# Score tiles paired so that one exponential covers a step, with the PSUM banks of scores and steady fills reassigned

A Trainium2 kernel in raw Bass, reviewed for correctness before it was run.

## The reference

~~~python
import numpy as np
import jax
import jax.numpy as jnp
def _softmax(x, axis=-1):
    return jax.nn.softmax(x, axis=axis)
def _gelu(x):
    return jax.nn.gelu(x, approximate=True)
def _silu(x):
    return jax.nn.silu(x)
def _sigmoid(x):
    return jax.nn.sigmoid(x)
def _layernorm(x, axis=-1, eps=1e-5):
    m = jnp.mean(x, axis=axis, keepdims=True)
    v = jnp.var(x, axis=axis, keepdims=True)
    return (x - m) / jnp.sqrt(v + eps)
def _scatter_add(tgt, idx, src, axis=0):
    return tgt.at[idx].add(src)
def _segment_sum(src, seg, n):
    return jax.ops.segment_sum(src, seg, n)
kernel_name = 'mk_conv_seq_d1_conv_nhwc512_a6ee92'
def setup_inputs(seed: int = 0):
    np.random.seed(seed)
    _w = jnp.asarray
    def _rec_inputs():
        import jax
        import jax.numpy as jnp
        _gk = jax.random.key(seed)
        x = 7.22e-05 + 1 * jax.random.normal(jax.random.fold_in(_gk, 1), (16, 32, 32, 512), jnp.float32)
        return x
    x = _rec_inputs()
    def _L0_conv_setup():
        import jax, jax.numpy as jnp
        import numpy as np
        N_HEADS = 8
        D_HEAD = 64
        SCALE = D_HEAD ** (-0.5)
        key = jax.random.key(seed)
        k1, k2, k3 = jax.random.split(key, 3)
        B, H, W, C = (16, 32, 32, 512)
        ft = jax.random.normal(k1, (B, H, W, C), dtype=jnp.float32)
        w_qkv = jax.random.normal(k2, (C, N_HEADS * D_HEAD * 3), dtype=jnp.float32) * C ** (-0.5)
        b_qkv = jnp.zeros((N_HEADS * D_HEAD * 3,), dtype=jnp.float32)
        w_out = jax.random.normal(k3, (N_HEADS * D_HEAD, C), dtype=jnp.float32) * (N_HEADS * D_HEAD) ** (-0.5)
        b_out = jnp.zeros((C,), dtype=jnp.float32)
        return {'ft': ft, 'w_qkv': w_qkv, 'b_qkv': b_qkv, 'w_out': w_out, 'b_out': b_out}
    _L0_conv_all = _L0_conv_setup()
    _L0_conv_in = {k: v for k, v in _L0_conv_all.items() if k in ('w_qkv', 'b_qkv', 'w_out', 'b_out', )}
    del _L0_conv_all
    return {
        "x": x,
        "L0_conv_w_qkv": _L0_conv_in["w_qkv"],
        "L0_conv_b_qkv": _L0_conv_in["b_qkv"],
        "L0_conv_w_out": _L0_conv_in["w_out"],
        "L0_conv_b_out": _L0_conv_in["b_out"],
    }
def reference(x, L0_conv_w_qkv, L0_conv_b_qkv, L0_conv_w_out, L0_conv_b_out):
    import jax
    import jax.numpy as jnp
    def _L0_conv_ref(ft, w_qkv, b_qkv, w_out, b_out):
        import jax, jax.numpy as jnp
        import numpy as np
        N_HEADS = 8
        D_HEAD = 64
        SCALE = D_HEAD ** (-0.5)
        B, H, W, C = ft.shape
        N = H * W
        x = ft.reshape(B, N, C)
        qkv = x @ w_qkv + b_qkv
        qkv = qkv.reshape(B, N, N_HEADS, 3 * D_HEAD)
        q, k, v = jnp.split(qkv, 3, axis=-1)
        attn = jnp.einsum('bxhd,byhd->bxyh', q, k) * SCALE
        attn = jax.nn.softmax(attn, axis=2)
        res = jnp.einsum('bxyh,byhd->bxhd', attn, v)
        res = res.reshape(B, N, N_HEADS * D_HEAD)
        res = res @ w_out + b_out
        res = res + x
        return res.reshape(B, H, W, C)
    def _gn(v, G=32, eps=1e-5):
        B_, H_, W_, C_ = v.shape
        g = v.reshape(B_, H_, W_, G, C_ // G)
        m = jnp.mean(g, axis=(1, 2, 4), keepdims=True)
        s = jnp.var(g, axis=(1, 2, 4), keepdims=True)
        return ((g - m) / jnp.sqrt(s + eps)).reshape(v.shape)
    def _ln_c(v, eps=1e-6):
        m = jnp.mean(v, axis=-1, keepdims=True)
        s = jnp.var(v, axis=-1, keepdims=True)
        return (v - m) / jnp.sqrt(s + eps)
    def _ln_t(v, eps=1e-5):
        m = jnp.mean(v, axis=-1, keepdims=True)
        s = jnp.var(v, axis=-1, keepdims=True)
        return (v - m) / jnp.sqrt(s + eps)
    def _to_tokens(v):
        B_, H_, W_, C_ = v.shape
        return v.reshape(B_, H_ * W_, C_)
    def _from_tokens(t, like):
        return t.reshape(like.shape)
    x = _L0_conv_ref(x, L0_conv_w_qkv, L0_conv_b_qkv, L0_conv_w_out, L0_conv_b_out)
    return x
_drawn_inputs = setup_inputs
def setup_inputs(seed=0):
    import zlib
    import numpy as np
    out = dict(_drawn_inputs(seed))
    spreads = {'L0_conv_b_qkv': (0.0, 0.1), 'L0_conv_b_out': (0.0, 0.1)}
    factors = {}
    for name, (base, spread) in spreads.items():
        noise = np.random.default_rng([zlib.crc32(name.encode()), seed]).standard_normal(out[name].shape)
        drawn = base * np.exp(spread * noise) if base else spread * noise
        out[name] = jnp.asarray(drawn.astype(out[name].dtype))
    for name, factor in factors.items():
        out[name] = (out[name] * factor).astype(out[name].dtype)
    return out
~~~

## The kernel before

This version passed the check below.

~~~python
import math
from contextlib import ExitStack
import concourse.bass as bass
from concourse import mybir
P = 128
BATCH, HEIGHT, WIDTH, CH = 16, 32, 32, 512
TOKENS = HEIGHT * WIDTH
HEADS, DIM = 8, 64
SCALE = DIM ** -0.5
PROB_BIAS = 8 * math.log(2)
QKV = 3 * DIM
TOKEN_TILES = TOKENS // P
CH_TILES = CH // P
HALF = 512
HALVES = TOKENS // HALF
Q_TILES = HALF // P
UNITS = HEADS * HALVES
STEPS_PER_UNIT = 4
STEPS = UNITS * STEPS_PER_UNIT
KEYS_PER_STEP = TOKENS // STEPS_PER_UNIT // P
X_SLOTS, Y_SLOTS, P_SLOTS = 4, 4, 3
SCORE_BANKS = (0, 1, 2, 7)
PV_BANK = 6
V_WIDTH = 2 * DIM + 2
PV_W = DIM + 1
FIRST_SLOT = -5
LAST_SLOT = STEPS + 1
MAX_TILES = (((0, 1), (2,)), ((3, 4), ()), ((5, 6), (7,)), ((), ()))
MAX_TILES_OF_UNIT = {0: (((0, 1), ()), ((2, 3), ()), ((4, 5), ()), ((6, 7), ())),
                     1: (((0, 1), ()), ((2, 3), ()), ((4, 5), (6,)), ((7,), ()))}
def max_tiles_of_slot(s, late=False):
    unit, slot = divmod(s + 5, STEPS_PER_UNIT)
    if not 0 <= unit < UNITS:
        return []
    tiles = MAX_TILES_OF_UNIT.get(unit, MAX_TILES)
    return [("row_max", unit, n // 2, n % 2) for n in tiles[slot][late]]
def shift_unit_of_slot(s):
    unit, rest = divmod(s + 2, Q_TILES)
    return unit if rest == 0 and 0 <= unit < UNITS else None
TERMS = 3 * CH_TILES
QK_PARTS = ({-5: (0, 1), -4: (1, 4), -3: (4, 8), -2: (8, TERMS)}, {0: (0, 6), 1: (6, TERMS)})
V_OF_SLOT = {-5: (4,), -4: (5,), -3: (6,), -2: (7,)}
def fills_of_slot(s):
    parts = [(("v", t), 0, TERMS) for t in V_OF_SLOT.get(s, ())]
    for h in range(1, HEADS):
        begin = 8 * (h - 1)
        for half in range(2):
            if s - begin in QK_PARTS[half]:
                parts.append((("qk", h, half), *QK_PARTS[half][s - begin]))
    tail = {STEPS - 2: (("o_transpose", 0), ("o_transpose", 1)),
            STEPS - 1: (("project", 0), ("o_transpose", 2)),
            STEPS: (("project", 1), ("o_transpose", 3), ("project", 2))}
    return parts + [(w, 0, TERMS) for w in tail.get(s, ())]
def completed_in_slot(s):
    return [w for w, _, last in fills_of_slot(s) if last == TERMS]
def is_first_half(w):
    return w[0] == "qk" and w[2] == 0
def consumed_in_slot(s):
    return ([w for w in completed_in_slot(s - 1) if is_first_half(w)]
            + [w for w in completed_in_slot(s) if not is_first_half(w)])
def high_parts_in_slot(s):
    parts = [(w, "k") for w in completed_in_slot(s - 1) if is_first_half(w)]
    for w in completed_in_slot(s):
        parts.append((w, "q" if is_first_half(w) else "qk"))
    return parts
def named(*names):
    kinds = {"T": ("x_transpose",), "V": ("v",), "Q": ("qk", 0)}
    return [(*kinds[name[0]], int(name[1])) for name in names]
BEFORE = named("T0", "T1", "T2", "T3", "V0", "T4", "T5", "Q0", "T6", "T7", "V1", "V2", "Q1", "V3")
AFTER = [("o_transpose", 4), ("project", 3), ("o_transpose", 5), ("project", 4), ("o_transpose", 6),
         ("project", 5), ("o_transpose", 7), ("project", 6), ("project", 7)]
SLOTS = range(FIRST_SLOT, LAST_SLOT + 1)
MAX_ORDER = []
for _s in SLOTS:
    MAX_ORDER += max_tiles_of_slot(_s) + max_tiles_of_slot(_s, late=True)
    if shift_unit_of_slot(_s) is not None:
        MAX_ORDER.append(("shift", shift_unit_of_slot(_s)))
MAX_AT = {w: n for n, w in enumerate(MAX_ORDER)}
MAXES = len(MAX_ORDER)
FILL_ORDER = BEFORE + [w for _s in SLOTS for w, _, last in fills_of_slot(_s) if last == TERMS] + AFTER
FILL_AT = {w: n for n, w in enumerate(FILL_ORDER)}
FILLS = len(FILL_ORDER)
assert FILL_ORDER == BEFORE + [w for _s in SLOTS for w in consumed_in_slot(_s)] + AFTER
HI_ORDER = [w for w in FILL_ORDER if w[0] != "project"]
HI_AT = {w: n for n, w in enumerate(HI_ORDER)}
HIS = len(HI_ORDER)
def fill_banks():
    banks, after = {}, 0
    for n, w in enumerate(FILL_ORDER):
        if w[0] in ("o_transpose", "project"):
            banks[w] = (3, 4, 5)[after % 3]
            after += 1
        elif w[0] == "qk" and w[1] > 0:
            banks[w] = 3
        elif w in BEFORE:
            banks[w] = (6, 7, 0, 1, 2, 3)[n % 6]
        else:
            banks[w] = 6 + w[1] % 2
    return banks
FILL_BANK = fill_banks()
def last_in_bank(w):
    before = [u for u in FILL_ORDER[:FILL_AT[w]] if FILL_BANK[u] == FILL_BANK[w]]
    return before[-1] if before else None
POOL_STEPS = (0, 2, 3, 4, 6, 7)
LAST_UNIT_POOL_STEPS = (STEPS - 4, STEPS - 2)
def on_pool(s):
    if s >= STEPS - STEPS_PER_UNIT:
        return s in LAST_UNIT_POOL_STEPS
    return s % (HALVES * STEPS_PER_UNIT) in POOL_STEPS
def low_parts(s):
    return sum(on_pool(t) == on_pool(s) for t in range(s + 1))
LOW_PARTS = {who: sum(on_pool(t) == who for t in range(STEPS)) for who in (False, True)}
def signals(batch, per_batch, n):
    return batch * per_batch + n
def signals_led(batch, per_batch, n):
    return batch * per_batch + n + 1
def attention_block(nc: bass.Bass, x, w_qkv, b_qkv, w_out, b_out, out):
    f32, f32r, f16 = mybir.dt.float32, mybir.dt.float32r, mybir.dt.float16
    ALU, ACT, AX = mybir.AluOpType, mybir.ActivationFunctionType, mybir.AxisListType
    assert MAXES % 2 == 0
    x_tok = x.rearrange("b h w c -> b (h w) c")
    out_tok = out.rearrange("b h w c -> b (h w) c")
    with ExitStack() as ctx:
        def sb(name, shape, dt):
            return ctx.enter_context(nc.sbuf_tensor(name, shape, dt))
        def sem(name):
            return ctx.enter_context(nc.semaphore(name))
        wqkv_hi = sb("wqkv_hi", [P, CH_TILES, HEADS * QKV], f32r)
        wqkv_lo = sb("wqkv_lo", [P, CH_TILES, HEADS * QKV], f32r)
        wout_hi = sb("wout_hi", [P, CH_TILES, CH], f32r)
        wout_lo = sb("wout_lo", [P, CH_TILES, CH], f32r)
        xT_hi = sb("xT_hi", [P, CH_TILES, TOKENS], f32r)
        xT_lo = sb("xT_lo", [P, CH_TILES, TOKENS], f32r)
        x_in = sb("x_in", [P, X_SLOTS, CH], f32)
        o_heads = sb("o_heads", [P, TOKEN_TILES, CH], f32)
        v_parts = sb("v_parts", [P, TOKEN_TILES, HEADS, V_WIDTH], f16)
        k_lo_hi = sb("k_lo_hi", [P, 2, TOKENS], f32r)
        k_shift = sb("k_shift", [P, 2, TOKENS], f32r)
        q_hi_hi = sb("q_hi_hi", [P, 2, TOKENS], f32r)
        q_shift = sb("q_shift", [P, 2, TOKENS], f32r)
        p_full = sb("p_full", [P, 2, KEYS_PER_STEP, HALF], f32)
        p_hi = sb("p_hi", [P, P_SLOTS, KEYS_PER_STEP, HALF], f16)
        p_lo = sb("p_lo", [P, P_SLOTS, KEYS_PER_STEP, HALF], f16)
        y_tile = sb("y_tile", [P, Y_SLOTS, CH], f32)
        identity = sb("identity", [P, P], f32)
        qk_bias = sb("qk_bias", [P, HEADS], f32)
        v_bias = sb("v_bias", [P, CH_TILES], f32)
        out_bias = sb("out_bias", [P, CH], f32)
        minus_block = sb("minus_block", [Q_TILES, Q_TILES, P], f32)
        max_parts = sb("max_parts", [P, 2, Q_TILES, 2], f32)
        row_max = sb("row_max", [P, 2, Q_TILES], f32)
        prob_bias = sb("prob_bias", [P, 1], f32)
        inv_sum = sb("inv_sum", [P, Q_TILES], f32)
        stage = o_heads
        zeros = p_full[:, 0, 0, 0:P]
        bias_hi, bias_lo = k_lo_hi[:, 0, 0:CH], k_lo_hi[:, 1, 0:CH]
        psum = ctx.enter_context(nc.psum_tensor("psum", [P, 8, HALF], f32))
        pv = psum[:, PV_BANK, 0:Q_TILES * PV_W].rearrange("p (t e) -> p t e", e=PV_W)
        def max_bank(w):
            return psum[:, 4 + MAX_AT[w] % 2, :]
        def fill_bank(w):
            return psum[:, FILL_BANK[w], :]
        def score_bank(tile):
            return psum[:, SCORE_BANKS[tile % len(SCORE_BANKS)], :]
        weights_in = sem("weights_in")
        consts_in = sem("consts_in")
        w_hi_done = sem("w_hi_done")
        w_lo_done = sem("w_lo_done")
        bias_product = sem("bias_product")
        bias_ready = sem("bias_ready")
        consts_ready = sem("consts_ready")
        fixed_ready = sem("fixed_ready")
        x_loaded = [sem(f"x_loaded{k}") for k in range(X_SLOTS)]
        y_loaded = [sem(f"y_loaded{k}") for k in range(Y_SLOTS)]
        y_stored = [sem(f"y_stored{k}") for k in range(Y_SLOTS)]
        y_biased = sem("y_biased")
        fill_ready = sem("fill_ready")
        fill_done = sem("fill_done")
        hi_done = sem("hi_done")
        max_tile_ready = sem("max_tile_ready")
        max_tile_done = sem("max_tile_done")
        k_shift_ready = [sem(f"k_shift_ready{k}") for k in range(HALVES)]
        q_hi_hi_ready = [sem(f"q_hi_hi_ready{k}") for k in range(HALVES)]
        scores_ready = sem("scores_ready")
        exp_done = sem("exp_done")
        p_lo_ready = [sem(f"p_lo_ready{k}") for k in range(2)]
        DVE, POOL = False, True
        pv_done = sem("pv_done")
        max_ready = sem("max_ready")
        inv_ready = sem("inv_ready")
        o_ready = sem("o_ready")
        zeroed = sem("zeroed")
        block = ctx.enter_context(nc.Block())
        def score_tiles(step):
            return [KEYS_PER_STEP * step + n for n in range(KEYS_PER_STEP)]
        def key_tile(step, n):
            return KEYS_PER_STEP * (step % STEPS_PER_UNIT) + n
        @block.sync
        def _(sp):
            for k in range(Y_SLOTS):
                sp.sem_inc(y_stored[k])
            w_view = w_qkv.rearrange("(c p) n -> p c n", p=P)
            wo_view = w_out.rearrange("(c p) n -> p c n", p=P)
            for c in range(CH_TILES):
                for n in range(2):
                    sp.dma_start(stage[:, 2 * c + n, :], w_view[:, c, n * HALF:(n + 1) * HALF]).then_inc(weights_in, 16)
            with nc.allow_non_contiguous_dma(reason="biases, once"):
                sp.dma_start(qk_bias[:, :], b_qkv.rearrange("(h e) -> e h", e=QKV)[0:P, :]).then_inc(consts_in, 16)
                for parity in range(2):
                    sp.dma_start(v_bias[parity * DIM:(parity + 1) * DIM, :],
                                 b_qkv.rearrange("(c h e) -> h e c", h=2, e=QKV)[parity, 2 * DIM:QKV, :]).then_inc(consts_in, 16)
            sp.dma_start(out_bias[:, :], b_out.rearrange("(o n) -> o n", o=1).broadcast_to([P, CH])).then_inc(consts_in, 16)
            for t in range(X_SLOTS):
                sp.dma_start(x_in[:, t, :], x_tok[0, t * P:(t + 1) * P, :]).then_inc(x_loaded[t], 16)
            sp.wait_ge(w_lo_done, 8)
            for c in range(CH_TILES):
                sp.dma_start(stage[:, c, :], w_view[:, c, 2 * HALF:3 * HALF]).then_inc(weights_in, 16)
                sp.dma_start(stage[:, 4 + c, :], wo_view[:, c, :]).then_inc(weights_in, 16)
            def batch(i, last):
                def copy_hi(h):
                    for half in range(HALVES):
                        cols = slice(half * HALF, (half + 1) * HALF)
                        sp.wait_ge(hi_done, signals(i, HIS, HI_AT["qk", h, half] + 1))
                        sp.dma_start(k_shift[DIM:P, h % 2, cols].bitcast(f32),
                                     k_lo_hi[DIM:P, h % 2, cols].bitcast(f32)).then_inc(k_shift_ready[half], 16)
                        sp.dma_start(q_hi_hi[DIM:P, h % 2, cols].bitcast(f32),
                                     q_hi_hi[0:DIM, h % 2, cols].bitcast(f32)).then_inc(q_hi_hi_ready[half], 16)
                def y_load(t):
                    sp.dma_start(y_tile[:, t % Y_SLOTS, :], x_tok[i, t * P:(t + 1) * P, :]).then_inc(y_loaded[t % Y_SLOTS], 16)
                for t in range(X_SLOTS, TOKEN_TILES):
                    sp.wait_ge(fill_ready, signals(i, FILLS, FILL_AT["x_transpose", t - X_SLOTS] + 1))
                    sp.dma_start(x_in[:, t % X_SLOTS, :], x_tok[i, t * P:(t + 1) * P, :]).then_inc(x_loaded[t % X_SLOTS], 16)
                for k in range(Y_SLOTS):
                    sp.wait_ge(y_stored[k], signals_led(i, 32, 0))
                copy_hi(0)
                for t in range(Y_SLOTS):
                    y_load(t)
                if not last:
                    for t in range(X_SLOTS):
                        sp.wait_ge(fill_ready, signals(i, FILLS, FILL_AT["x_transpose", t + X_SLOTS] + 1))
                        sp.dma_start(x_in[:, t, :], x_tok[i + 1, t * P:(t + 1) * P, :]).then_inc(x_loaded[t], 16)
                for h in range(1, HEADS):
                    copy_hi(h)
                for t in range(TOKEN_TILES):
                    sp.wait_ge(fill_done, signals_led(i, FILLS, FILL_AT["project", t] + 1))
                    sp.dma_start(out_tok[i, t * P:(t + 1) * P, :], y_tile[:, t % Y_SLOTS, :]).then_inc(y_stored[t % Y_SLOTS], 16)
                    if t + Y_SLOTS < TOKEN_TILES:
                        sp.wait_ge(y_stored[t % Y_SLOTS], signals_led(i, 32, 16))
                        y_load(t + Y_SLOTS)
            with sp.Fori(0, BATCH - 1) as i:
                batch(i, False)
            batch(BATCH - 1, True)
            for k in range(Y_SLOTS):
                sp.wait_ge(y_stored[k], signals_led(BATCH, 32, 0))
        @block.gpsimd
        def _(pool):
            nc.gpsimd.memset(identity[:, :], 0.0).then_inc(consts_ready, 1)
            nc.gpsimd.memset(minus_block[:, :, :], 0.0).then_inc(consts_ready, 1)
            pool.wait_ge(consts_ready, 2)
            nc.gpsimd.affine_select(out=identity[:, :], in_=identity[:, :], compare_op=ALU.not_equal, fill=1.0,
                                    base=0, pattern=[[-1, P]], channel_multiplier=1).then_inc(consts_ready, 1)
            nc.gpsimd.affine_select(out=minus_block[:, :, :], in_=minus_block[:, :, :], compare_op=ALU.not_equal,
                                    fill=-1.0, base=0, pattern=[[-1, Q_TILES], [0, P]],
                                    channel_multiplier=1).then_inc(consts_ready, 1)
            pool.wait_ge(bias_ready, 1)
            pool.sem_inc(p_lo_ready[POOL])
            with pool.Fori(0, BATCH) as i:
                def step_lo(s):
                    pool.wait_ge(exp_done, signals_led(i, KEYS_PER_STEP * STEPS, score_tiles(s)[-1] + 1))
                    pool.wait_ge(pv_done, signals_led(i, STEPS, max(s + 1 - P_SLOTS, 0)))
                    nc.gpsimd.tensor_tensor(p_lo[:, s % P_SLOTS, :, :], p_full[:, s % 2, :, :],
                                            p_hi[:, s % P_SLOTS, :, :], ALU.subtract).then_inc(p_lo_ready[POOL], 1)
                def y_bias(t):
                    pool.wait_ge(y_loaded[t % Y_SLOTS], signals(i, 32, 16 * (t // Y_SLOTS + 1)))
                    nc.gpsimd.tensor_tensor(y_tile[:, t % Y_SLOTS, :], y_tile[:, t % Y_SLOTS, :], out_bias[:, :],
                                            ALU.add).then_inc(y_biased, 1)
                for s in range(0, LAST_SLOT + 1):
                    if s < STEPS and on_pool(s):
                        step_lo(s)
                    if s % STEPS_PER_UNIT == 2 and s // STEPS_PER_UNIT < Y_SLOTS:
                        y_bias(s // STEPS_PER_UNIT)
                for t in range(Y_SLOTS, TOKEN_TILES):
                    y_bias(t)
        @block.tensor
        def _(pe):
            pe.wait_ge(consts_ready, 4)
            pe.wait_ge(w_lo_done, 2 * TOKEN_TILES + CH_TILES)
            pe.wait_ge(fixed_ready, 1)
            for c in range(CH_TILES):
                cols = slice(c * P, (c + 1) * P)
                nc.tensor.matmul(psum[:, 5, :], bias_hi[:, cols], wout_hi[:, c, :], start=c == 0, stop=False)
                nc.tensor.matmul(psum[:, 5, :], bias_hi[:, cols], wout_lo[:, c, :], start=False, stop=False)
                last = nc.tensor.matmul(psum[:, 5, :], bias_lo[:, cols], wout_hi[:, c, :], start=False,
                                        stop=c == CH_TILES - 1)
            last.then_inc(bias_product, 1)
            pe.sem_inc(pv_done)
            with pe.Fori(0, BATCH) as i:
                def claim_fill(w):
                    before = last_in_bank(w)
                    if before is None and FILL_BANK[w] in SCORE_BANKS:
                        pe.wait_ge(exp_done, signals_led(i, KEYS_PER_STEP * STEPS, 0))
                    if before is not None:
                        pe.wait_ge(fill_done, signals_led(i, FILLS, FILL_AT[before] + 1))
                    elif FILL_BANK[w] == 3:
                        pe.wait_ge(fill_done, signals_led(i, FILLS, 0))
                    if before is None and FILL_BANK[w] == PV_BANK:
                        pe.wait_ge(o_ready, signals_led(i, UNITS, 0))
                    if before is None and FILL_BANK[w] in (4, 5):
                        pe.wait_ge(max_tile_done, signals_led(i, MAXES, MAXES))
                    return fill_bank(w)
                def claim_max(w):
                    n = MAX_AT[w]
                    if n < 2:
                        pe.wait_ge(fill_done, signals_led(i, FILLS, 0))
                    else:
                        pe.wait_ge(max_tile_done, signals_led(i, MAXES, n - 1))
                    return max_bank(w)
                def three_terms(a_hi, a_lo, b_hi, b_lo):
                    return [pair for c in range(CH_TILES) for pair in
                            ((a_hi(c), b_hi(c)), (a_hi(c), b_lo(c)), (a_lo(c), b_hi(c)))]
                def v_cols(w):
                    return lambda c: w[:, c, :].rearrange("p (h e) -> p h e", e=QKV)[:, :, 2 * DIM:QKV]
                def terms_of(w):
                    if w[0] == "qk":
                        toks = slice(w[2] * HALF, (w[2] + 1) * HALF)
                        cols = slice(w[1] * QKV, w[1] * QKV + 2 * DIM)
                        return three_terms(lambda c: wqkv_hi[:, c, cols], lambda c: wqkv_lo[:, c, cols],
                                           lambda c: xT_hi[:, c, toks], lambda c: xT_lo[:, c, toks])
                    toks = slice(w[1] * P, (w[1] + 1) * P)
                    left = lambda c: xT_hi[:, c, toks], lambda c: xT_lo[:, c, toks]
                    if w[0] == "v":
                        return three_terms(*left, v_cols(wqkv_hi), v_cols(wqkv_lo))
                    return three_terms(*left, lambda c: wout_hi[:, c, :], lambda c: wout_lo[:, c, :])
                def projection(w, first, last):
                    if first == 0:
                        claim_fill(w)
                        source = {"qk": lambda: ("x_transpose", 4 * w[2] + 3), "v": lambda: ("x_transpose", w[1]),
                                  "project": lambda: ("o_transpose", w[1])}[w[0]]()
                        pe.wait_ge(fill_done, signals_led(i, FILLS, FILL_AT[source] + 1))
                    for n, (a, b) in list(enumerate(terms_of(w)))[first:last]:
                        matmul = nc.tensor.matmul(fill_bank(w), a, b, start=n == 0, stop=n == TERMS - 1)
                    if last == TERMS:
                        matmul.then_inc(fill_ready, 1)
                def transpose(w):
                    dst, t = claim_fill(w), w[1]
                    if w[0] == "x_transpose":
                        pe.wait_ge(x_loaded[t % X_SLOTS], signals(i, 32, 16 * (t // X_SLOTS + 1)))
                        src = x_in[:, t % X_SLOTS, :]
                    else:
                        pe.wait_ge(o_ready, signals_led(i, UNITS, UNITS - 1 + t // Q_TILES))
                        src = o_heads[:, t, :]
                    for c in range(CH_TILES):
                        last = nc.tensor.transpose(dst[:, c * P:(c + 1) * P], src[:, c * P:(c + 1) * P], identity[:, :])
                    last.then_inc(fill_ready, 1)
                def fill(w, first=0, last=TERMS):
                    if w[0] in ("x_transpose", "o_transpose"):
                        transpose(w)
                    else:
                        projection(w, first, last)
                def row_max_tile(w):
                    _, u, q_tile, k_half = w
                    h, half = divmod(u, HALVES)
                    dst = claim_max(w)
                    pe.wait_ge(fill_done, signals_led(i, FILLS, FILL_AT["qk", h, 1] + 1))
                    pe.wait_ge(q_hi_hi_ready[half], signals(i, HEADS * 16, (h + 1) * 16))
                    q0 = half * HALF + q_tile * P
                    nc.tensor.matmul(dst, q_hi_hi[:, h % 2, q0:q0 + P],
                                     k_lo_hi[:, h % 2, k_half * HALF:(k_half + 1) * HALF],
                                     start=True, stop=True).then_inc(max_tile_ready, 1)
                def shift_tile(u):
                    dst = claim_max(("shift", u))
                    pe.wait_ge(max_ready, signals_led(i, UNITS, u + 1))
                    nc.tensor.transpose(dst[0:Q_TILES, 0:P], row_max[:, u % 2, :],
                                        identity[:, :]).then_inc(max_tile_ready, 1)
                def step_scores(s):
                    u = s // STEPS_PER_UNIT
                    h, half = divmod(u, HALVES)
                    if s == 0:
                        pe.wait_ge(fill_done, signals_led(i, FILLS, FILL_AT[BEFORE[-1]] + 1))
                    if s % STEPS_PER_UNIT == 0:
                        pe.wait_ge(max_tile_done, signals_led(i, MAXES, MAX_AT["shift", u] + 1))
                        if half == 0:
                            for k in range(HALVES):
                                pe.wait_ge(k_shift_ready[k], signals(i, HEADS * 16, (h + 1) * 16))
                    cols = slice(half * HALF, (half + 1) * HALF)
                    for n, tile in enumerate(score_tiles(s)):
                        pe.wait_ge(exp_done, signals_led(i, KEYS_PER_STEP * STEPS, max(tile + 1 - len(SCORE_BANKS), 0)))
                        keys = slice(key_tile(s, n) * P, (key_tile(s, n) + 1) * P)
                        nc.tensor.matmul(score_bank(tile), k_lo_hi[:, h % 2, keys], q_hi_hi[:, h % 2, cols],
                                         start=True, stop=False)
                        nc.tensor.matmul(score_bank(tile), k_shift[:, h % 2, keys], q_shift[:, h % 2, cols],
                                         start=False, stop=True).then_inc(scores_ready, 1)
                def step_pv(s):
                    u = s // STEPS_PER_UNIT
                    h = u // HALVES
                    if s == 0:
                        pe.wait_ge(fill_done, signals_led(i, FILLS, FILL_AT["v", TOKEN_TILES - 1] + 1))
                    if s % STEPS_PER_UNIT == 0:
                        pe.wait_ge(o_ready, signals_led(i, UNITS, u))
                    pe.wait_ge(exp_done, signals_led(i, KEYS_PER_STEP * STEPS, score_tiles(s)[-1] + 1))
                    pe.wait_ge(p_lo_ready[on_pool(s)], signals_led(i, LOW_PARTS[on_pool(s)], low_parts(s)))
                    for n in range(KEYS_PER_STEP):
                        kt = key_tile(s, n)
                        for qt in range(Q_TILES):
                            qs = slice(qt * P, (qt + 1) * P)
                            hi, lo = p_hi[:, s % P_SLOTS, n, qs], p_lo[:, s % P_SLOTS, n, qs]
                            nc.tensor.matmul(pv[:, qt, :], hi, v_parts[:, kt, h, DIM:DIM + PV_W],
                                             start=kt == 0 and qt == 0, stop=False, skip_group_check=True)
                            nc.tensor.matmul(pv[:, qt, 0:DIM], hi, v_parts[:, kt, h, 0:DIM],
                                             start=False, stop=False, skip_group_check=True)
                            last = nc.tensor.matmul(pv[:, qt, :], lo, v_parts[:, kt, h, DIM:DIM + PV_W],
                                                    start=False, stop=kt == TOKEN_TILES - 1, skip_group_check=True)
                    last.then_inc(pv_done, 1)
                for w in BEFORE:
                    fill(w)
                for s in SLOTS:
                    if s == STEPS:
                        step_pv(s - 1)
                    for w in max_tiles_of_slot(s):
                        row_max_tile(w)
                    fills_after_scores = s >= 0 and s % (HALVES * STEPS_PER_UNIT) == 0
                    if not fills_after_scores:
                        for part in fills_of_slot(s):
                            fill(*part)
                    if 0 <= s + 1 < STEPS:
                        step_scores(s + 1)
                    if fills_after_scores:
                        for part in fills_of_slot(s):
                            fill(*part)
                    for w in max_tiles_of_slot(s, late=True):
                        row_max_tile(w)
                    if shift_unit_of_slot(s) is not None:
                        shift_tile(shift_unit_of_slot(s))
                    if 1 <= s < STEPS:
                        step_pv(s - 1)
                for w in AFTER:
                    fill(w)
        @block.scalar
        def _(act):
            for n in range(2 * TOKEN_TILES):
                rnd, slot = divmod(n, 8)
                if slot == 0:
                    act.wait_ge(weights_in, 128 * (rnd + 1))
                if rnd == 0:
                    c, part = divmod(slot, 2)
                    dst = wqkv_hi[:, c, part * HALF:(part + 1) * HALF]
                elif slot < CH_TILES:
                    dst = wqkv_hi[:, slot, 2 * HALF:3 * HALF]
                else:
                    dst = wout_hi[:, slot - CH_TILES, :]
                nc.scalar.copy(dst, stage[:, slot, :]).then_inc(w_hi_done, 1)
            act.wait_ge(consts_in, 64)
            act.wait_ge(fixed_ready, 1)
            for c in range(CH_TILES):
                nc.scalar.activation(bias_hi[:, c * P:(c + 1) * P], zeros, ACT.Identity, bias=v_bias[:, c:c + 1]).then_inc(w_hi_done, 1)
            act.sem_inc(exp_done)
            with act.Fori(0, BATCH) as i:
                def transposed_hi(w):
                    t = w[1]
                    act.wait_ge(fill_ready, signals(i, FILLS, FILL_AT[w] + 1))
                    nc.scalar.copy(xT_hi[:, :, t * P:(t + 1) * P],
                                   fill_bank(w).rearrange("p (c k) -> p c k", c=CH_TILES)).then_inc(hi_done, 1)
                def qk_hi(w, matrices):
                    _, h, half = w
                    cols = slice(half * HALF, (half + 1) * HALF)
                    act.wait_ge(fill_ready, signals(i, FILLS, FILL_AT[w] + 1))
                    if "q" in matrices:
                        nc.scalar.activation(q_hi_hi[0:DIM, h % 2, cols], fill_bank(w)[0:DIM, :], ACT.Identity,
                                             bias=qk_bias[0:DIM, h:h + 1])
                    if "k" in matrices:
                        nc.scalar.activation(k_lo_hi[DIM:P, h % 2, cols], fill_bank(w)[DIM:P, :], ACT.Identity,
                                             bias=qk_bias[DIM:P, h:h + 1]).then_inc(hi_done, 1)
                def v_hi(w):
                    act.wait_ge(fill_ready, signals(i, FILLS, FILL_AT[w] + 1))
                    nc.scalar.copy(v_parts[:, w[1], :, DIM:2 * DIM],
                                   fill_bank(w).rearrange("p (h d) -> p h d", d=DIM)).then_inc(hi_done, 1)
                def take_hi(w, matrices="qk"):
                    if w[0] == "v":
                        v_hi(w)
                    elif w[0] == "qk":
                        qk_hi(w, matrices)
                    elif w[0] in ("x_transpose", "o_transpose"):
                        transposed_hi(w)
                def exp_tile(s, n):
                    tile = score_tiles(s)[n]
                    act.wait_ge(scores_ready, signals(i, KEYS_PER_STEP * STEPS, tile + 1))
                    if n == 0:
                        if s < 2:
                            for who in (False, True):
                                act.wait_ge(p_lo_ready[who], signals_led(i, LOW_PARTS[who], 0))
                        else:
                            act.wait_ge(p_lo_ready[on_pool(s - 2)],
                                        signals_led(i, LOW_PARTS[on_pool(s - 2)], low_parts(s - 2)))
                        act.wait_ge(pv_done, signals_led(i, STEPS, max(s + 1 - P_SLOTS, 0)))
                    nc.scalar.activation(p_full[:, s % 2, n, :], score_bank(tile), ACT.Exp, scale=SCALE, bias=prob_bias[:, :])
                    nc.scalar.activation(p_hi[:, s % P_SLOTS, n, :], score_bank(tile), ACT.Exp,
                                         scale=SCALE, bias=prob_bias[:, :]).then_inc(exp_done, 1)
                for w in BEFORE:
                    take_hi(w)
                for s in SLOTS:
                    if 0 <= s < STEPS:
                        exp_tile(s, 0)
                    if 0 <= s < STEPS:
                        exp_tile(s, 1)
                    for part in high_parts_in_slot(s):
                        take_hi(*part)
                for w in AFTER:
                    take_hi(w)
        @block.vector
        def _(dve):
            nc.vector.memset(k_shift[0:DIM, :, :].bitcast(f32), 0.0).then_inc(zeroed, 1)
            nc.vector.memset(q_shift[0:DIM, :, :].bitcast(f32), 0.0)
            nc.vector.memset(v_parts[:, :, :, 2 * DIM:V_WIDTH], 1.0)
            nc.vector.memset(zeros, 0.0)
            nc.vector.memset(prob_bias[:, :], PROB_BIAS)
            dve.wait_ge(zeroed, 1)
            nc.vector.memset(k_shift[0:Q_TILES, :, :].bitcast(f32), 1.0).then_inc(fixed_ready, 1)
            for n in range(2 * TOKEN_TILES):
                rnd, slot = divmod(n, 8)
                dve.wait_ge(w_hi_done, n + 1)
                if rnd == 0:
                    c, part = divmod(slot, 2)
                    where = (slice(None), c, slice(part * HALF, (part + 1) * HALF))
                    hi, lo = wqkv_hi[where], wqkv_lo[where]
                elif slot < CH_TILES:
                    where = (slice(None), slot, slice(2 * HALF, 3 * HALF))
                    hi, lo = wqkv_hi[where], wqkv_lo[where]
                else:
                    hi, lo = wout_hi[:, slot - CH_TILES, :], wout_lo[:, slot - CH_TILES, :]
                nc.vector.tensor_tensor(lo, stage[:, slot, :], hi.bitcast(f32), ALU.subtract).then_inc(w_lo_done, 1)
            dve.wait_ge(consts_in, 64)
            for c in range(CH_TILES):
                dve.wait_ge(w_hi_done, 2 * TOKEN_TILES + c + 1)
                cols = slice(c * P, (c + 1) * P)
                nc.vector.tensor_scalar(bias_lo[:, cols], bias_hi[:, cols].bitcast(f32), v_bias[:, c:c + 1], -1.0,
                                        ALU.subtract, ALU.mult).then_inc(w_lo_done, 1)
            dve.wait_ge(bias_product, 1)
            nc.vector.tensor_tensor(out_bias[:, :], psum[:, 5, :], out_bias[:, :], ALU.add).then_inc(bias_ready, 1)
            dve.wait_ge(consts_ready, 4)
            for led in (fill_done, max_tile_done, p_lo_ready[DVE], o_ready, max_ready):
                dve.sem_inc(led)
            with dve.Fori(0, BATCH) as i:
                def transposed_lo(w):
                    t = w[1]
                    dve.wait_ge(hi_done, signals(i, HIS, HI_AT[w] + 1))
                    toks = slice(t * P, (t + 1) * P)
                    nc.vector.tensor_tensor(xT_lo[:, :, toks], fill_bank(w).rearrange("p (c k) -> p c k", c=CH_TILES),
                                            xT_hi[:, :, toks].bitcast(f32), ALU.subtract).then_inc(fill_done, 1)
                def v_lo(w):
                    t = w[1]
                    dve.wait_ge(hi_done, signals(i, HIS, HI_AT[w] + 1))
                    nc.vector.tensor_tensor(v_parts[:, t, :, 0:DIM], fill_bank(w).rearrange("p (h d) -> p h d", d=DIM),
                                            v_parts[:, t, :, DIM:2 * DIM], ALU.subtract).then_inc(fill_done, 1)
                def qk_lo(w):
                    _, h, half = w
                    src = fill_bank(w)
                    dve.wait_ge(hi_done, signals(i, HIS, HI_AT[w] + 1))
                    cols = slice(half * HALF, (half + 1) * HALF)
                    nc.vector.scalar_tensor_tensor(k_lo_hi[0:DIM, h % 2, cols], src[DIM:P, :], qk_bias[DIM:P, h:h + 1],
                                                   k_lo_hi[DIM:P, h % 2, cols].bitcast(f32), ALU.add, ALU.subtract)
                    nc.vector.scalar_tensor_tensor(q_shift[DIM:P, h % 2, cols], src[0:DIM, :], qk_bias[0:DIM, h:h + 1],
                                                   q_hi_hi[0:DIM, h % 2, cols].bitcast(f32), ALU.add,
                                                   ALU.subtract).then_inc(fill_done, 1)
                def project_add(w):
                    t = w[1]
                    dve.wait_ge(y_biased, signals(i, TOKEN_TILES, t + 1))
                    y = y_tile[:, t % Y_SLOTS, :]
                    nc.vector.tensor_tensor(y, fill_bank(w), y, ALU.add).then_inc(fill_done, 1)
                def take(w):
                    dve.wait_ge(fill_ready, signals(i, FILLS, FILL_AT[w] + 1))
                    {"x_transpose": transposed_lo, "o_transpose": transposed_lo, "v": v_lo, "qk": qk_lo,
                     "project": project_add}[w[0]](w)
                def row_max_part(w):
                    _, u, q_tile, k_half = w
                    dve.wait_ge(max_tile_ready, signals(i, MAXES, MAX_AT[w] + 1))
                    if (q_tile, k_half) == (0, 0):
                        dve.wait_ge(max_ready, signals_led(i, UNITS, max(u - 1, 0)))
                    nc.vector.reduce_max(max_parts[:, u % 2, q_tile, k_half:k_half + 1], max_bank(w),
                                         AX.X).then_inc(max_tile_done, 1)
                def join_max(u):
                    dve.wait_ge(max_tile_done, signals_led(i, MAXES, MAX_AT["row_max", u, Q_TILES - 1, 1] + 1))
                    nc.vector.tensor_reduce(row_max[:, u % 2, :], max_parts[:, u % 2, :, :], AX.X,
                                            ALU.max).then_inc(max_ready, 1)
                def shift_rows(u):
                    h, half = divmod(u, HALVES)
                    w = ("shift", u)
                    dve.wait_ge(max_tile_ready, signals(i, MAXES, MAX_AT[w] + 1))
                    nc.vector.tensor_tensor(
                        q_shift[0:Q_TILES, h % 2, half * HALF:(half + 1) * HALF].rearrange("r (t q) -> r t q", q=P),
                        max_bank(w)[0:Q_TILES, 0:P].rearrange("r (o q) -> r o q", o=1).broadcast_to([Q_TILES, Q_TILES, P]),
                        minus_block[:, :, :], ALU.mult).then_inc(max_tile_done, 1)
                def step_lo(s):
                    dve.wait_ge(exp_done, signals_led(i, KEYS_PER_STEP * STEPS, score_tiles(s)[-1] + 1))
                    dve.wait_ge(pv_done, signals_led(i, STEPS, max(s + 1 - P_SLOTS, 0)))
                    nc.vector.tensor_tensor(p_lo[:, s % P_SLOTS, :, :], p_full[:, s % 2, :, :],
                                            p_hi[:, s % P_SLOTS, :, :], ALU.subtract).then_inc(p_lo_ready[DVE], 1)
                def unit_output(u):
                    h, half = divmod(u, HALVES)
                    dve.wait_ge(pv_done, signals_led(i, STEPS, STEPS_PER_UNIT * (u + 1)))
                    nc.vector.reciprocal(inv_sum[:, :].rearrange("p (t o) -> p t o", o=1),
                                         pv[:, :, DIM:PV_W]).then_inc(inv_ready, 1)
                    dve.wait_ge(inv_ready, signals(i, UNITS, u + 1))
                    nc.vector.tensor_tensor(
                        o_heads[:, half * Q_TILES:(half + 1) * Q_TILES, h * DIM:(h + 1) * DIM], pv[:, :, 0:DIM],
                        inv_sum[:, :].rearrange("p (t o) -> p t o", o=1).broadcast_to([P, Q_TILES, DIM]),
                        ALU.mult).then_inc(o_ready, 1)
                for w in BEFORE:
                    take(w)
                for s in SLOTS:
                    if s >= STEPS:
                        if s == STEPS:
                            unit_output(UNITS - 1)
                        for w in consumed_in_slot(s):
                            take(w)
                    for w in max_tiles_of_slot(s):
                        row_max_part(w)
                        if w[2:] == (Q_TILES - 1, 1):
                            join_max(w[1])
                    if s < 0:
                        for w in consumed_in_slot(s):
                            take(w)
                    if 5 <= s < STEPS and s % STEPS_PER_UNIT == 1:
                        unit_output((s - 5) // STEPS_PER_UNIT)
                    if 0 <= s < STEPS and not on_pool(s):
                        step_lo(s)
                    for w in max_tiles_of_slot(s, late=True):
                        row_max_part(w)
                        if w[2:] == (Q_TILES - 1, 1):
                            join_max(w[1])
                    if 0 <= s < STEPS:
                        for w in consumed_in_slot(s):
                            take(w)
                    if shift_unit_of_slot(s) is not None:
                        shift_rows(shift_unit_of_slot(s))
                for w in AFTER:
                    take(w)
_INPUTS = ["x", "L0_conv_w_qkv", "L0_conv_b_qkv", "L0_conv_w_out", "L0_conv_b_out"]
def kernel(**inputs):
    import numpy as np
    import concourse.bacc as bacc
    from concourse.bass_utils import run_bass_kernel_spmd
    nc = bacc.Bacc("TRN2", target_bir_lowering=False, num_devices=1)
    arrays, args = {}, []
    for name in _INPUTS:
        a = np.ascontiguousarray(inputs[name])
        arrays[f"in_{name}"] = a
        args.append(nc.dram_tensor(f"in_{name}", a.shape, mybir.dt.from_np(a.dtype), kind="ExternalInput").ap())
    result = nc.dram_tensor("result", (BATCH, HEIGHT, WIDTH, CH), mybir.dt.float32, kind="ExternalOutput").ap()
    attention_block(nc, *args, result)
    done = run_bass_kernel_spmd(nc, [arrays], core_ids=[0])
    return done.results[0]["result"]
~~~

## The change

The change lets ScalarE process a whole step of scores, two adjacent PSUM banks, with one Exp instruction per output instead of one per key tile, halving the number of activations and their fixed cost. To make each pair contiguous, scores take banks 0 to 3 as two alternating pairs. The steady fill bank for later heads' q/k projections, and for part of the output tail, becomes bank 7. The semaphores `scores_ready` and `exp_done` now count steps instead of tiles.

~~~diff
--- before.py
+++ after.py
@@ -18,9 +18,10 @@
 STEPS_PER_UNIT = 4
 STEPS = UNITS * STEPS_PER_UNIT
 KEYS_PER_STEP = TOKENS // STEPS_PER_UNIT // P
 X_SLOTS, Y_SLOTS, P_SLOTS = 4, 4, 3
-SCORE_BANKS = (0, 1, 2, 7)
+SCORE_BANKS = (0, 1, 2, 3)
+FILL_BANK_STEADY = 7
 PV_BANK = 6
 V_WIDTH = 2 * DIM + 2
 PV_W = DIM + 1
 FIRST_SLOT = -5
@@ -87,12 +88,12 @@
 def fill_banks():
     banks, after = {}, 0
     for n, w in enumerate(FILL_ORDER):
         if w[0] in ("o_transpose", "project"):
-            banks[w] = (3, 4, 5)[after % 3]
+            banks[w] = (FILL_BANK_STEADY, 4, 5)[after % 3]
             after += 1
         elif w[0] == "qk" and w[1] > 0:
-            banks[w] = 3
+            banks[w] = FILL_BANK_STEADY
         elif w in BEFORE:
             banks[w] = (6, 7, 0, 1, 2, 3)[n % 6]
         else:
             banks[w] = 6 + w[1] % 2
@@ -159,10 +160,10 @@
         def max_bank(w):
             return psum[:, 4 + MAX_AT[w] % 2, :]
         def fill_bank(w):
             return psum[:, FILL_BANK[w], :]
-        def score_bank(tile):
-            return psum[:, SCORE_BANKS[tile % len(SCORE_BANKS)], :]
+        def score_banks(s):
+            return psum[:, KEYS_PER_STEP * (s % 2):KEYS_PER_STEP * (s % 2 + 1), :]
         weights_in = sem("weights_in")
         consts_in = sem("consts_in")
         w_hi_done = sem("w_hi_done")
         w_lo_done = sem("w_lo_done")
@@ -190,10 +191,8 @@
         inv_ready = sem("inv_ready")
         o_ready = sem("o_ready")
         zeroed = sem("zeroed")
         block = ctx.enter_context(nc.Block())
-        def score_tiles(step):
-            return [KEYS_PER_STEP * step + n for n in range(KEYS_PER_STEP)]
         def key_tile(step, n):
             return KEYS_PER_STEP * (step % STEPS_PER_UNIT) + n
         @block.sync
         def _(sp):
@@ -265,9 +264,9 @@
             pool.wait_ge(bias_ready, 1)
             pool.sem_inc(p_lo_ready[POOL])
             with pool.Fori(0, BATCH) as i:
                 def step_lo(s):
-                    pool.wait_ge(exp_done, signals_led(i, KEYS_PER_STEP * STEPS, score_tiles(s)[-1] + 1))
+                    pool.wait_ge(exp_done, signals_led(i, STEPS, s + 1))
                     pool.wait_ge(pv_done, signals_led(i, STEPS, max(s + 1 - P_SLOTS, 0)))
                     nc.gpsimd.tensor_tensor(p_lo[:, s % P_SLOTS, :, :], p_full[:, s % 2, :, :],
                                             p_hi[:, s % P_SLOTS, :, :], ALU.subtract).then_inc(p_lo_ready[POOL], 1)
                 def y_bias(t):
@@ -297,9 +296,9 @@
             with pe.Fori(0, BATCH) as i:
                 def claim_fill(w):
                     before = last_in_bank(w)
                     if before is None and FILL_BANK[w] in SCORE_BANKS:
-                        pe.wait_ge(exp_done, signals_led(i, KEYS_PER_STEP * STEPS, 0))
+                        pe.wait_ge(exp_done, signals_led(i, STEPS, 0))
                     if before is not None:
                         pe.wait_ge(fill_done, signals_led(i, FILLS, FILL_AT[before] + 1))
                     elif FILL_BANK[w] == 3:
                         pe.wait_ge(fill_done, signals_led(i, FILLS, 0))
@@ -382,23 +381,24 @@
                         if half == 0:
                             for k in range(HALVES):
                                 pe.wait_ge(k_shift_ready[k], signals(i, HEADS * 16, (h + 1) * 16))
                     cols = slice(half * HALF, (half + 1) * HALF)
-                    for n, tile in enumerate(score_tiles(s)):
-                        pe.wait_ge(exp_done, signals_led(i, KEYS_PER_STEP * STEPS, max(tile + 1 - len(SCORE_BANKS), 0)))
+                    pe.wait_ge(exp_done, signals_led(i, STEPS, max(s - 1, 0)))
+                    for n in range(KEYS_PER_STEP):
                         keys = slice(key_tile(s, n) * P, (key_tile(s, n) + 1) * P)
-                        nc.tensor.matmul(score_bank(tile), k_lo_hi[:, h % 2, keys], q_hi_hi[:, h % 2, cols],
+                        nc.tensor.matmul(score_banks(s)[:, n, :], k_lo_hi[:, h % 2, keys], q_hi_hi[:, h % 2, cols],
                                          start=True, stop=False)
-                        nc.tensor.matmul(score_bank(tile), k_shift[:, h % 2, keys], q_shift[:, h % 2, cols],
-                                         start=False, stop=True).then_inc(scores_ready, 1)
+                        last = nc.tensor.matmul(score_banks(s)[:, n, :], k_shift[:, h % 2, keys],
+                                                q_shift[:, h % 2, cols], start=False, stop=True)
+                    last.then_inc(scores_ready, 1)
                 def step_pv(s):
                     u = s // STEPS_PER_UNIT
                     h = u // HALVES
                     if s == 0:
                         pe.wait_ge(fill_done, signals_led(i, FILLS, FILL_AT["v", TOKEN_TILES - 1] + 1))
                     if s % STEPS_PER_UNIT == 0:
                         pe.wait_ge(o_ready, signals_led(i, UNITS, u))
-                    pe.wait_ge(exp_done, signals_led(i, KEYS_PER_STEP * STEPS, score_tiles(s)[-1] + 1))
+                    pe.wait_ge(exp_done, signals_led(i, STEPS, s + 1))
                     pe.wait_ge(p_lo_ready[on_pool(s)], signals_led(i, LOW_PARTS[on_pool(s)], low_parts(s)))
                     for n in range(KEYS_PER_STEP):
                         kt = key_tile(s, n)
                         for qt in range(Q_TILES):
@@ -480,29 +480,25 @@
                     elif w[0] == "qk":
                         qk_hi(w, matrices)
                     elif w[0] in ("x_transpose", "o_transpose"):
                         transposed_hi(w)
-                def exp_tile(s, n):
-                    tile = score_tiles(s)[n]
-                    act.wait_ge(scores_ready, signals(i, KEYS_PER_STEP * STEPS, tile + 1))
-                    if n == 0:
-                        if s < 2:
-                            for who in (False, True):
-                                act.wait_ge(p_lo_ready[who], signals_led(i, LOW_PARTS[who], 0))
-                        else:
-                            act.wait_ge(p_lo_ready[on_pool(s - 2)],
-                                        signals_led(i, LOW_PARTS[on_pool(s - 2)], low_parts(s - 2)))
-                        act.wait_ge(pv_done, signals_led(i, STEPS, max(s + 1 - P_SLOTS, 0)))
-                    nc.scalar.activation(p_full[:, s % 2, n, :], score_bank(tile), ACT.Exp, scale=SCALE, bias=prob_bias[:, :])
-                    nc.scalar.activation(p_hi[:, s % P_SLOTS, n, :], score_bank(tile), ACT.Exp,
+                def exp_step(s):
+                    act.wait_ge(scores_ready, signals(i, STEPS, s + 1))
+                    if s < 2:
+                        for who in (False, True):
+                            act.wait_ge(p_lo_ready[who], signals_led(i, LOW_PARTS[who], 0))
+                    else:
+                        act.wait_ge(p_lo_ready[on_pool(s - 2)],
+                                    signals_led(i, LOW_PARTS[on_pool(s - 2)], low_parts(s - 2)))
+                    act.wait_ge(pv_done, signals_led(i, STEPS, max(s + 1 - P_SLOTS, 0)))
+                    nc.scalar.activation(p_full[:, s % 2, :, :], score_banks(s), ACT.Exp, scale=SCALE, bias=prob_bias[:, :])
+                    nc.scalar.activation(p_hi[:, s % P_SLOTS, :, :], score_banks(s), ACT.Exp,
                                          scale=SCALE, bias=prob_bias[:, :]).then_inc(exp_done, 1)
                 for w in BEFORE:
                     take_hi(w)
                 for s in SLOTS:
                     if 0 <= s < STEPS:
-                        exp_tile(s, 0)
-                    if 0 <= s < STEPS:
-                        exp_tile(s, 1)
+                        exp_step(s)
                     for part in high_parts_in_slot(s):
                         take_hi(*part)
                 for w in AFTER:
                     take_hi(w)
@@ -589,9 +585,9 @@
                         q_shift[0:Q_TILES, h % 2, half * HALF:(half + 1) * HALF].rearrange("r (t q) -> r t q", q=P),
                         max_bank(w)[0:Q_TILES, 0:P].rearrange("r (o q) -> r o q", o=1).broadcast_to([Q_TILES, Q_TILES, P]),
                         minus_block[:, :, :], ALU.mult).then_inc(max_tile_done, 1)
                 def step_lo(s):
-                    dve.wait_ge(exp_done, signals_led(i, KEYS_PER_STEP * STEPS, score_tiles(s)[-1] + 1))
+                    dve.wait_ge(exp_done, signals_led(i, STEPS, s + 1))
                     dve.wait_ge(pv_done, signals_led(i, STEPS, max(s + 1 - P_SLOTS, 0)))
                     nc.vector.tensor_tensor(p_lo[:, s % P_SLOTS, :, :], p_full[:, s % 2, :, :],
                                             p_hi[:, s % P_SLOTS, :, :], ALU.subtract).then_inc(p_lo_ready[DVE], 1)
                 def unit_output(u):
~~~

## The check

The check is the build for the chip, then a run in the instruction-level simulator with its race detector on. The run must end, and the outputs must be finite and agree with the reference within bounds. The ways it can end:

A. it passes
B. a data race: two accesses to the same memory (SBUF, PSUM or DRAM) that nothing orders, a PSUM bank conflict among them
C. a semaphore race: a wait that different increments can meet, or an increment or clear that is not ordered with a wait and can change what the wait sees
D. deadlock or hang: instructions wait on each other for ever, whether the build finds the cycle, the simulator stops, or the run times out
E. NaN or inf turns up in an output or on the way
F. wrong values: finite, but they differ from the reference by more than the check allows
G. a read of memory that was never written or still holds another tile's data, or an access out of bounds
H. the build refuses the kernel: no space, an operand or instruction that the hardware rules do not allow, or a check of the builder such as low-precision accumulation
I. the chip stops the program with an error

## The review, before the run

**Step counting.** `scores_ready` rises once per step, on the last matmul, and ScalarE waits for `signals(i, STEPS, s + 1)`. TensorE matmuls complete in order, so one increment covers both banks. `exp_done` rises after the second Exp of a step. All its waits, in `step_lo` on both engines, `step_pv`, `step_scores` and `claim_fill`, now use `STEPS`. Safe.

**Reuse of score banks.** Step s writes pair s % 2 and waits for `max(s - 1, 0)` led, which means the exponential of step s-2 is finished. Step 0 also waits for the last fill of `BEFORE`, which covers V2, the last fill in bank 3. Safe.

**Shapes.** `score_banks(s)` is [128, 2, 512], matching `p_full[:, s % 2, :, :]` and `p_hi[:, s % P_SLOTS, :, :]`. Each matmul still writes one bank. No call to `score_tiles` remains. The slot guards on `p_lo_ready` and `pv_done` are unchanged. Safe.

**Bank 7 as the steady fill bank.** This place deserves the least trust. Bank 3 used to hold every `qk` with h ≥ 1, and no fill from slot -5 onward shared it until the tail. Bank 7 is not free in that way: `banks[w] = 6 + w[1] % 2` puts V5 and V7 there.

The projection `("qk", 1, 0)` is spread over slots -5 to -2 by `QK_PARTS`: terms 0–1, 1–4, 4–8 and 8–12. V4 to V7 are issued in those same slots. In slot -5 TensorE issues V4 (bank 6), then `fill(("qk", 1, 0), 0, 1)`. Because `first == 0`, that call runs `claim_fill`.

`last_in_bank` searches `FILL_ORDER`, which is ordered by completion. `BEFORE` has indices 0–13, V4–V7 have 14–17, and `("qk", 1, 0)` has 18. The latest earlier entry in bank 7 is V7, at index 17.

TensorE therefore executes `pe.wait_ge(fill_done, signals_led(i, FILLS, FILL_AT[before] + 1))`, which in batch 0 is a wait for 19. `fill_done` starts with one led increment and gains one per fill VectorE consumes. Only `BEFORE` and V4 have been issued, so it can reach at most 1 + 15 = 16.

V5, V6 and V7 come later in TensorE's own stream, so the wait cannot be met. In the old version the predecessor in bank 3 was V2, already issued, and the wait was met.

The other engines then stop. ScalarE waits for V5's `fill_ready`, VectorE for the third `max_tile_ready`, GpSimd for `exp_done`, and SP for `hi_done` of head 1. The assertion on `FILL_ORDER` compares only order, so it does not see the bank overlap.

Relaxing the wait alone would not help. V5 and V7 would start new groups in bank 7 while the q/k partial sum is open there. The Trainium skill's "PSUM — Partial Sum Buffer" page says such a start clears the whole bank's written bits, and here the columns also overlap, so the sum would be lost.

**Second weakness, across batches.** The tail rotation now ends with project 7 in bank 7. The next batch's T1 also uses bank 7, with `before is None`. `claim_fill` guards first use of banks 0–3, 4, 5 and 6, but bank 7 has left `SCORE_BANKS` and `elif FILL_BANK[w] == 3` was not moved. TensorE could overwrite bank 7 while VectorE still reads project 7. That would be a race in batch 1, but batch 0 never ends.

**Unchanged.** SBUF staging, DMA semaphores, row-max banks 4/5 and the numerics are as before. The prefix before slot -5 keeps the same fill banks, so nothing earlier should fail.

Chances: A 1%, B 4%, C 1%, D 91%, E 0.5%, F 1%, G 0.5%, H 1%, I 0%.

Forecast: D

## The result

The version deadlocked.

~~~text
DeadlockException: Deadlock detected!
simulate(): machine quiescent with 7 timeline(s) still parked — deadlock:
  core 0 I-197: parked on SemWait { wait: SyncWait { sync_type: semaphore, id: 123, ant_name: Some("hi_done"), wait_mode: sem_ge_reg, wait_value: None, wait_reg: Some("SP_tmp_194") }, receive_overhead_ns: 0 }
  core 0 I-424: parked on SemWait { wait: SyncWait { sync_type: semaphore, id: 131, ant_name: Some("exp_done"), wait_mode: sem_ge_reg, wait_value: None, wait_reg: Some("Pool_tmp_420") }, receive_overhead_ns: 8 }
  core 0 I-4675: parked on SemWait { wait: SyncWait { sync_type: semaphore, id: 121, ant_name: Some("fill_ready"), wait_mode: sem_ge_reg, wait_value: None, wait_reg: Some("Activation_tmp_4672") }, receive_overhead_ns: 8 }
  core 0 I-4677: parked on DeviceAcquire { device: Engine { engine: Activation, component: WAIT_STAGE }, role: OTHER, parts: DeviceParts { mask: 65535, mode: 0 } }
  core 0 I-5571: parked on SemWait { wait: SyncWait { sync_type: semaphore, id: 124, ant_name: Some("max_tile_ready"), wait_mode: sem_ge_reg, wait_value: None, wait_reg: Some("DVE_tmp_5568") }, receive_overhead_ns: 7 }
  core 0 I-5573: parked on DeviceAcquire { device: Engine { engine: DVE, component: WAIT_STAGE }, role: OTHER, parts: DeviceParts { mask: 65535, mode: 0 } }
  core 0 I-933: parked on SemWait { wait: SyncWait { sync_type: semaphore, id: 122, ant_name: Some("fill_done"), wait_mode: sem_ge_reg, wait_value: None, wait_reg: Some("PE_tmp_930") }, receive_overhead_ns: 12 }
  Core 0: PE waits for DVE, DVE waits for PE.
  The program has branches, so an instruction said to be still to come may never run.
  Core 0: PE is stuck at I-933 (EventSemaphore, just before kernel.py:340): fill_done (Sem122) is 16 and must be >= 19. DVE I-5452 (TensorTensor, kernel.py:543) adds 1 on each pass of its loop, and DVE is stuck in that loop at I-5571; 47 more instructions would add to it.
  Core 0: DVE is stuck at I-5571 (TensorReduce, kernel.py:574): max_tile_ready (Sem124) is 2 and must be >= 3. PE I-911 (Matmult, kernel.py:366) adds 1 on each pass of its loop, and PE is stuck in that loop at I-933; 143 more instructions would add to it.
  Core 0: ACT is stuck at I-4675 (TensorCopy, kernel.py:475): fill_ready (Sem121) is 15 and must be >= 16. PE I-747 (Matmult, kernel.py:352) adds 1 on each pass of its loop, and PE is stuck in that loop at I-933; 47 more instructions would add to it.
[cut]
~~~

## The repair

A later version passed the same check. Against the failing version:

~~~diff
--- before.py
+++ after.py
@@ -96,7 +96,7 @@
         elif w in BEFORE:
             banks[w] = (6, 7, 0, 1, 2, 3)[n % 6]
         else:
-            banks[w] = 6 + w[1] % 2
+            banks[w] = (6, 3)[w[1] % 2]
     return banks
 FILL_BANK = fill_banks()
 def last_in_bank(w):
@@ -300,7 +300,7 @@
                         pe.wait_ge(exp_done, signals_led(i, STEPS, 0))
                     if before is not None:
                         pe.wait_ge(fill_done, signals_led(i, FILLS, FILL_AT[before] + 1))
-                    elif FILL_BANK[w] == 3:
+                    elif FILL_BANK[w] == FILL_BANK_STEADY:
                         pe.wait_ge(fill_done, signals_led(i, FILLS, 0))
                     if before is None and FILL_BANK[w] == PV_BANK:
                         pe.wait_ge(o_ready, signals_led(i, UNITS, 0))
@@ -376,6 +376,8 @@
                     h, half = divmod(u, HALVES)
                     if s == 0:
                         pe.wait_ge(fill_done, signals_led(i, FILLS, FILL_AT[BEFORE[-1]] + 1))
+                    if s == 1:
+                        pe.wait_ge(fill_done, signals_led(i, FILLS, FILL_AT["v", TOKEN_TILES - 1] + 1))
                     if s % STEPS_PER_UNIT == 0:
                         pe.wait_ge(max_tile_done, signals_led(i, MAXES, MAX_AT["shift", u] + 1))
                         if half == 0:
~~~

## Which parts matter

Each of these was run through the same check:

- only the part of the repair at lines 99 to 99 (from `banks[w] = 6 + w[1] % 2`) of the failing version: failed with a data race ("PsumBankConflict: PSUM bank conflict (core 0): PE WRITE(psum) and the earlier DVE READ(psum) both use PSUM bank 7, partitions 0-31, and nothing orders them: the earlier instruction is DVE instruction #300 and engine PE is only synchronized with DVE instructions through #298. Two engines may not access one 2048-byte PSUM bank within the same 32-partition quadrant at the same time, reads included and whether or not their bytes overlap (here partitions 0-127 on DVE and 0-127 on PE): the bank is one single-ported RAM per partition and the hardware does not a")
- only the part of the repair at lines 303 to 303 (from `elif FILL_BANK[w] == 3:`) of the failing version: deadlocked, as before
- only the part of the repair at lines 379 to 379 (from `if s % STEPS_PER_UNIT == 0:`) of the failing version: deadlocked, as before
- the repair without its part at lines 99 to 99 (from `banks[w] = 6 + w[1] % 2`) of the failing version: deadlocked, as before
- the repair without its part at lines 303 to 303 (from `elif FILL_BANK[w] == 3:`) of the failing version: failed with a data race ("PsumBankConflict: PSUM bank conflict (core 0): PE WRITE(psum) and the earlier DVE READ(psum) both use PSUM bank 7, partitions 0-31, and nothing orders them: the earlier instruction is DVE instruction #300 and engine PE is only synchronized with DVE instructions through #298. Two engines may not access one 2048-byte PSUM bank within the same 32-partition quadrant at the same time, reads included and whether or not their bytes overlap (here partitions 0-127 on DVE and 0-127 on PE): the bank is one single-ported RAM per partition and the hardware does not a")
- the repair without its part at lines 379 to 379 (from `if s % STEPS_PER_UNIT == 0:`) of the failing version: passed the check

## Why

**Fault.** The change gives the q/k projections of heads 1 and up `banks[w] = FILL_BANK_STEADY`, which is 7, and leaves `banks[w] = 6 + w[1] % 2` in place, which puts V5 and V7 in bank 7 too. `("qk", 1, 0)` is spread over slots -5 to -2, the same slots that issue V4 to V7.

**Order on TensorE.** In slot -5 it issues two row-max tiles, then V4, then `fill(("qk", 1, 0), 0, 1)`. Later in the same stream come V5 in slot -4, V6 in slot -3 and V7 in slot -2.

The waiter is the claim in slot -5. `claim_fill` asks `last_in_bank`, which searches `FILL_ORDER`. That list is ordered by completion: `BEFORE` is 0–13, V4–V7 are 14–17, and `("qk", 1, 0)` is 18. The latest earlier entry in bank 7 is V7 at 17, so the wait in the first batch is 17 + 1 + 1 = 19.

The holder, V7, stands behind the waiter in TensorE's own program. `fill_done` holds the leading 1 plus 15 consumed fills (`BEFORE` and V4), hence "fill_done (Sem122) is 16 and must be >= 19".

The other lines follow. ScalarE waits for fill 16, which is V5. VectorE has taken two row-max tiles and waits for the third, which TensorE would issue in slot -4. The "PE waits for DVE, DVE waits for PE" cycle is the tool's view of this, but the root is TensorE waiting for its own later work. In the old version the claim was on bank 3, whose predecessor V2 had already been issued.

**Repair, line 99.** `(6, 3)[w[1] % 2]` moves V5 and V7 to bank 3. The predecessor of `("qk", 1, 0)` in bank 7 is then V3, index 13, a wait for 15 that is met. This cures the deadlock: alone it removes the hang, and without it the hang stays.

**Repair, line 303.** This cures a second, independent fault that the deadlock hid. The tail rotation ends with project 7 in bank 7, and T1 of the next batch is the first fill there. With `elif FILL_BANK[w] == 3:` that claim gets no wait. Line 99 alone gives the bank 7 conflict, and so does the repair without line 303.

Counting VectorE's compute instructions without waits or increments, there are 27 before the loop and 273 per batch. The 300th is thus project 7's add in the first batch, and the 298th is the subtraction that takes the last output transpose, which TensorE waited for before projecting token tile 7. This matches the message, if the tool counts that way. The new test makes T1 wait until all fills of the batch before are consumed, so the ordering is real.

**Repair, line 379.** The `s == 1` wait plays no part in the result: without it the version passed. Step 1 writes banks 2 and 3, and V7 is now in bank 3. But VectorE takes V7 in slot -2 before `shift_rows(0)`, and step 0 already waits for that shift through `max_tile_done`.

**Not settled.** Whether V5 and V7 would spoil the open partial sum if only the wait were removed is not run. The paired exponential and the step counts were kept by the passing version, so they are not at fault.

## On a chip

Yes, it would hang on a chip: the semaphore value that TensorE waits for can only come from work later in its own stream, as the code shows, and the Trainium skill's "Debugging Trainium Hangs" page lists unsatisfiable semaphore waits as a cause of kernel hangs. The hidden bank 7 conflict is also a real hazard there, since an unordered TensorE write and VectorE read of one bank can raise a collision or spoil the data, by the skill page on PSUM that the review cites; neither was run on a chip.

## The review in hindsight

The forecast was right. The deciding step was to compute `last_in_bank` for `("qk", 1, 0)` from `FILL_ORDER` while holding it against the order in which TensorE issues the parts: "The latest earlier entry in bank 7 is V7, at index 17." From that came the wait for 19 and the ceiling of 16, both of which the tool printed. The places where ScalarE and VectorE stop were also named correctly.

The second weakness, the missing wait in the claim of bank 7 across batches, was confirmed as a race by the run of line 99 alone. The review rightly ranked it behind the deadlock, because the first batch never ends. No real flaw shows.

## What to carry to other kernels

When a buffer or bank is reassigned, list every user of the new one in both completion order and issue order. If work is split into parts that interleave with other work, a "previous user" taken from completion order may lie later in the waiter's own stream, and an assertion that compares orders only will not notice. Then search for every guard that names the old number, above all the first use in the next loop trip; here a deadlock in the first trip hid such a race.
